# A change to a kernel

A Trainium2 kernel in raw Bass. Each change is traced through the code before it is run; then its result is given, and at the end why.

## The inputs

The reference program's inputs, by name, type and shape:

~~~text
x: float32 [16, 256, 256]
ctx_1024: float32 [16, 256, 256]
g_xattn: float32 [1]
g_ffn: float32 [1]
L0_xattn_W_kv: float32 [512, 256]
L0_xattn_b_kv: float32 [512]
L0_xattn_W_out: float32 [256, 256]
L0_xattn_b_out: float32 [256]
L0_ffn_gate_w: float32 [8, 256]
L0_ffn_w1: float32 [8, 256, 1024]
L0_ffn_w2: float32 [8, 1024, 256]
~~~

## The kernel

This version passes the check below. Parts that the changes do not touch are left out, as marked.

~~~python
from contextlib import ExitStack
import concourse.bass as bass
from concourse import mybir
def flamingo_gated_block_kernel(nc, x, ctx_in, g_xattn, g_ffn, W_kv, b_kv, W_out, b_out, gate_w, w1, w2, out):
    fp32 = mybir.dt.float32
    bf16 = mybir.dt.bfloat16
    f32r = mybir.dt.float32r
    ALU = mybir.AluOpType
    ACT = mybir.ActivationFunctionType
    AX = mybir.AxisListType
    B, T, D = x.shape
    E, _, F = w1.shape
    P = 128
    H = 16
    DK = D // H
    CAP = 2 * T // E
    G = 4
    BG = B // G
    J = T // P
    TG = BG * J
    DC = D // P
    FC = F // P
    EP = E // 2
    HK, HC = 10, 11
    HP = H - min(HK, HC)
    BV = 2
    NR = TG + 2
    EPS = 1e-5
# ... lines 29 to 32 left out
    x2_d = nc.dram_tensor("x2_scratch", [B * J, P, D], fp32).ap()
    Q = 4
    FQ = F // Q
    w1_q = w1.rearrange("e (c p) (q f) -> e q p c f", p=P, q=Q)
    w1x_d = nc.dram_tensor("w1_parts", [E * Q, P, 2, DC, FQ], fp32).ap()
    w2_d = w2.rearrange("e (f p) d -> e p f d", p=P)
    es = ExitStack()
    with es:
        def sb(name, shape, dt=fp32):
            return es.enter_context(nc.sbuf_tensor(name, shape, dt))
        def sb_overlaid(first, second):
            with nc.sbuf_tensor(*first) as one:
                pass
            return one, sb(*second)
        def sem(name):
            return es.enter_context(nc.semaphore(name))
        def sems(name, k):
            return [sem(f"{name}{i}") for i in range(k)]
        ident = sb("ident", [P, P])
        minus_ident = sb("minus_ident", [P, P], f32r)
# ... lines 53 to 59 left out
        woT = sb("woT", [P, DC, D])
        gwT = sb("gwT", [P, DC, E])
        bias_b = sb("bias_b", [3, 3 * D], bf16)
        xt = sb("xt", [P, 4, D])
        ct = sb("ct", [P, 2, D])
        ctT = sb("ctT", [P, DC, P])
        q = sb("q", [P, 2, D])
        kvs = sb("kvs", [P, 2, 2 * D])
        hp1, prod_v = sb_overlaid(("hp1", [P, max(HK, HC) * DK * DK], f32r), ("prod_v", [P, max(HK, HC) * DK * DK], fp32))
        prod_p = sb("prod_p", [P, HP * DK * DK])
        wrow = prod_v[:, 0:6 * D].rearrange("p (a c) -> p a c", c=D)
        bias_row = prod_v[0:1, 6 * D:9 * D]
        gwrow = prod_v[0:E, 9 * D:10 * D]
        bias_pc = prod_p[0:1, :].bitcast(bf16)[:, 0:9 * D].rearrange("o (k n) -> o k n", k=3)
        tree_a = sb("tree_a", [P, HP * DK * 8])
        tree_b = sb("tree_b", [P, HP * DK * 4])
        tree_c = sb("tree_c", [P, HP * DK * 2])
        S = sb("S", [P, H * DK])
        Sc = sb("Sc", [P, H * DK])
        mx = sb("mx", [P, H])
        Ex = sb("Ex", [P, H * DK])
        den = sb("den", [P, H])
        rden = sb("rden", [P, H])
        co = sb("co", [P, D])
        con = sb("con", [P, D])
        coT = sb("coT", [P, DC, P])
        x2 = sb("x2", [P, 2, D])
        st1 = sb("st1", [P, 6])
        st2 = sb("st2", [P, 6])
        mv = sb("mv", [P, 2, 2])
        ve = sb("ve", [P, 2])
        rs = sb("rs", [P, 2])
        xn = sb("xn", [P, 2, D])
        xnh = sb("xnh", [P, TG, D], f32r)
        xnl = sb("xnl", [P, TG, D], f32r)
        xnT = sb("xnT", [P, DC, P])
        lg = sb("lg", [P, J, BG, E])
        lgs = sb("lgs", [P, J, BG, E])
        gmx = sb("gmx", [P, J * BG])
        pe_ = sb("pe_", [P, J, BG, E])
        gsum = sb("gsum", [P, J * BG])
        grec = sb("grec", [P, J * BG])
        pr = sb("pr", [P, J, BG, E])
        work, mask, cum = (prod_v[0:BG * E, T * k:T * (k + 1)] for k in range(3))
        top8 = sb("top8", [BG * E, 8])
        spare = sb("spare", [P, 1])
        posm = sb("posm", [P, T])
        posT = sb("posT", [P, J, BG, E])
        Sel, hT = sb_overlaid(("Sel", [P, BG, J, E, CAP], f32r), ("hT", [P, 2, FC, BG * CAP], fp32))
        xin = sb("xin", [P, 2, DC, E, BG, CAP], f32r)
        GT = sb("GT", [P, BG, EP, T])
        w1in, w1s = sb_overlaid(("w1in", [P, Q, 2, DC, FQ], fp32), ("w1s", [P, Q, 2, DC, FQ], f32r))
        w2l, w2s = sb_overlaid(("w2l", [P, 2, FC, D], f32r), ("w2s", [P, 2, FC, D], fp32))
        w2h = xnh
        hh = [xnl[:, :, :], hp1[:, 0:FC * BG * CAP].rearrange("p (f n) -> p f n", f=FC)]
        hl = Sel[:, :, :, :, :].rearrange("p (x y) j e s -> p x (y j e s)", x=2).rearrange("p x (f n) -> p x f n", f=FC)
        ys = sb("ys", [P, 2, 2, D])
        Y = sb("Y", [P, BG, EP, D])
        Gs = Y[:, :, :, :].rearrange("p b e t -> p b (e t)").rearrange("p b (j e s) -> p b j e s", j=J, e=E)
        w1raw = Y
        xr = sb("xr", [P, 4, D])
        bank = [es.enter_context(nc.psum_tensor(f"bank{i}", [P, 512], fp32)) for i in range(8)]
        KV, S0, S1, HB, YB = bank[0:2], bank[2], bank[3], bank[4:6], bank[6:8]
        XB = HB + [S1]
        CB = HB + YB
        rest_loaded = sem("rest_loaded")
        setup_loaded, setup_b, gates_loaded, gates_tanh = sem("setup_loaded"), sem("setup_b"), sem("gates_loaded"), sem("gates_tanh")
        ident_ready, consts_ready = sem("ident_ready"), sem("consts_ready")
        setup_t, setup_ev = sem("setup_t"), sem("setup_ev")
        bias_rows, bias_step, bias_moved = sem("bias_rows"), sem("bias_step"), sem("bias_moved")
        mv_set, grec_ready = sem("mv_set"), sem("grec_ready")
        x_loaded, c_loaded = sems("x_loaded", 4), sems("c_loaded", 2)
        ctT_psum, ctT_ready, kv_psum, kvs_ready = sem("ctT_psum"), sem("ctT_ready"), sem("kv_psum"), sem("kvs_ready")
        st_x, st_x2, mv_ready, ve_ready, rs_ready = sem("st_x"), sem("st_x2"), sem("mv_ready"), sem("ve_ready"), sem("rs_ready")
        q_ready, xn_ready = sem("q_ready"), sem("xn_ready")
        xnh_ready, xnl_ready = sem("xnh_ready"), sem("xnl_ready")
        prodv_s, prodp_s, tree_s = sem("prodv_s"), sem("prodp_s"), sem("tree_s")
        Sv_done, Sp_done, mx_done, Sc_ready, E_ready, den_done, rden_done = (
            sem("Sv_done"), sem("Sp_done"), sem("mx_done"), sem("Sc_ready"), sem("E_ready"), sem("den_done"), sem("rden_done"))
        cov_done, cop_done, con_ready = sem("cov_done"), sem("cop_done"), sem("con_ready")
        coT_psum, coT_ready, wo_psum, x2_ready, x2_stored = (
            sem("coT_psum"), sem("coT_ready"), sem("wo_psum"), sem("x2_ready"), sems("x2_stored", 2))
        xnT_psum, xnT_ready, lg_psum, lg_ready = sem("xnT_psum"), sem("xnT_ready"), sem("lg_psum"), sem("lg_ready")
        gstep, gexp_ready, pr_ready, prT_psum, work_ready, found8, removed8, mask_ready, cum_ready, posm_ready = (
            sem("gstep"), sem("gexp_ready"), sem("pr_ready"), sem("prT_psum"), sem("work_ready"), sem("found8"),
            sem("removed8"), sem("mask_ready"), sem("cum_ready"), sem("posm_ready"))
        posT_psum, posT_ready, sel_ready = sem("posT_psum"), sem("posT_ready"), sem("sel_ready")
        w2h_ready, w2l_ready, hh_ready, hl_ready = sem("w2h_ready"), sem("w2l_ready"), sem("hh_ready"), sem("hl_ready")
        gs_ready, gsv_ready = sem("gs_ready"), sem("gsv_ready")
        gt_psum, gt_ready, xin_psum, xin_ready = sem("gt_psum"), sem("gt_ready"), sem("xin_psum"), sem("xin_ready")
        w1_loaded, w2_loaded = sems("w1_loaded", Q), sems("w2_loaded", 2)
        raw_loaded, high_made, low_psum, low_made, parts_stored = (
            sems("raw_loaded", Q), sem("high_made"), sem("low_psum"), sem("low_made"), sems("parts_stored", Q))
        minus_ready, w1_ready = sem("minus_ready"), sem("w1_ready")
        h_psum, h_ready, y_psum, y_ready = sem("h_psum"), sem("h_ready"), sem("y_psum"), sem("y_ready")
        y_moved = [sems("y_moved_even", 2), sems("y_moved_odd", 2)]
        comb_psum, fin_ready = sem("comb_psum"), sem("fin_ready")
        xr_loaded, out_stored = sems("xr_loaded", 4), sems("out_stored", 4)
        out_done = sem("out_done")
        block = es.enter_context(nc.Block())
        @block.sync
        def _(sp):
            def load_x(g, i):
                t = g * TG + i
                if not (isinstance(g, int) and g == 0 and i < 4):
                    sp.wait_ge(x2_ready, t - 3)
                sp.dma_start(xt[:, i % 4, :], x_t[bass.ds(t, 1)].rearrange("o p c -> p (o c)")).then_inc(x_loaded[i % 4], 16)
            def load_c(g, i):
                t = g * TG + i
                if not (isinstance(g, int) and g == 0 and i < 2):
                    sp.wait_ge(ctT_psum, t - 1)
                sp.dma_start(ct[:, i % 2, :], c_t[bass.ds(t, 1)].rearrange("o p c -> p (o c)")).then_inc(c_loaded[i % 2], 16)
            def store_x2(g, i, known=False):
                t = g * TG + i
                if not known:
                    sp.wait_ge(x2_ready, t + 1)
                sp.dma_start(x2_d[bass.ds(t, 1)].rearrange("o p c -> p (o c)"), x2[:, i % 2, :]).then_inc(x2_stored[i % 2], 16)
            def load_w1(g, e, k):
                if not (isinstance(g, int) and g == 0 and e == 0):
                    sp.wait_ge(h_psum, Q * (g * E + e - 1) + k + 1)
                sp.dma_start(w1in[:, k], w1x_d[Q * (e % E) + k]).then_inc(w1_loaded[k], 16)
            def load_raw(e, k):
                if e > 0:
                    sp.wait_ge(low_psum, Q * (e - 1) + k + 1)
                sp.dma_start(w1raw[:, k, 0:DC, :], w1_q[e, k]).then_inc(raw_loaded[k], 16)
            def store_parts(e, k):
                sp.wait_ge(low_made, Q * e + k + 1)
                sp.dma_start(w1x_d[Q * e + k], w1s[:, k].bitcast(fp32)).then_inc(parts_stored[k], 16)
            def load_w2(g, e):
                if not (isinstance(g, int) and g == 0 and e < 2):
                    sp.wait_ge(y_psum, 2 * (g * E + e - 1))
                sp.dma_start(w2s[:, e % 2, :, :], w2_d[e % E]).then_inc(w2_loaded[e % 2], 16)
            def move_y(g, e):
                n = g * E + e
                sp.wait_ge(y_ready, 2 * n + 2)
                for beta in range(2):
                    rows = slice(CAP * (e % 2), CAP * (e % 2) + CAP)
                    sp.dma_start(Y[rows, beta:BG:2, e // 2, :], ys[CAP * beta:CAP * beta + CAP, e % 2, :, :]).then_inc(y_moved[e % 2][beta], 16)
            def load_xr(g, i):
                if i >= 4:
                    sp.wait_ge(out_stored[i % 4], 16 * (g + 1))
                sp.dma_start(xr[:, i % 4, :], x2_d[bass.ds(g * TG + i, 1)].rearrange("o p c -> p (o c)")).then_inc(xr_loaded[i % 4], 16)
            def finish(g):
                for i in range(TG):
                    store_out(g, i)
                    if i + 4 < TG:
                        load_xr(g, i + 4)
                sp.wait_ge(out_done, 16 * (TG - 4) * (g + 1))
            def store_out(g, i):
                t = g * TG + i
                sp.wait_ge(fin_ready, t + 1)
                sp.dma_start(o_t[bass.ds(t, 1)].rearrange("o p c -> p (o c)"), xr[:, i % 4, :]).then_inc(out_stored[i] if i < 4 else out_done, 16)
            sp.dma_start(con[0:1, 0:D], b_kv.rearrange("(o a n) -> o a n", o=1, a=2)[:, 0, :]).then_inc(setup_b, 16)
            sp.dma_start(co[0:1, 0:D], b_kv.rearrange("(o a n) -> o a n", o=1, a=2)[:, 1, :]).then_inc(setup_b, 16)
            sp.dma_start(bias_row[0:1, 2 * D:3 * D], b_out.rearrange("(o n) -> o n", o=1)).then_inc(setup_b, 16)
            sp.dma_start(ct[:, 0, :], c_t[0]).then_inc(c_loaded[0], 16)
            for a in range(DC):
                sp.dma_start(wrow[:, 4 + a, :], W_out[P * a:P * (a + 1), :]).then_inc(rest_loaded, 16)
            sp.dma_start(gwrow[:, :], gate_w).then_inc(rest_loaded, 16)
            sp.dma_start(xt[:, 0, :], x_t[0]).then_inc(x_loaded[0], 16)
            sp.dma_start(gates[:, 0:1], g_xattn.rearrange("(a n) -> a n", a=1).broadcast_to([P, 1])).then_inc(gates_loaded, 16)
            sp.dma_start(gates[:, 1:2], g_ffn.rearrange("(a n) -> a n", a=1).broadcast_to([P, 1])).then_inc(gates_loaded, 16)
            load_x(0, 1)
            load_c(0, 1)
            sp.wait_ge(bias_step, 5)
            for k in range(3):
                sp.dma_start(bias_b[k:k + 1, :], bias_pc[0:1, k, :]).then_inc(bias_moved, 16)
            load_x(0, 2)
            for k in range(Q):
                load_raw(0, k)
            for e in range(2):
                load_w2(0, e)
            def slot_loads(g, i):
                if i + 3 < TG:
                    load_x(g, i + 3)
                if i + 2 < TG:
                    load_c(g, i + 2)
            for i in range(TG):
                slot_loads(0, i)
                for k in range(Q):
                    store_parts(i, k)
                    if i + 1 < E:
                        load_raw(i + 1, k)
                if i > 0:
                    store_x2(0, i - 1)
            for stored in parts_stored:
                sp.wait_ge(stored, 16 * E)
# ... lines 247 to 282 left out
        def _(pool):
# ... lines 284 to 297 left out
            def rsqrt(n):
                pool.wait_ge(ve_ready, n + 1)
                pool.tensor_tensor(rs[:, :], ve[:, :], neg_half[:, :], ALU.pow).then_inc(rs_ready, 1)
# ... lines 301 to 316 left out
            def low_xn(g, i):
                pool.wait_ge(xnh_ready, g * TG + i + 1)
                pool.tensor_tensor(xnl[:, i, :], xn[:, i % 2, :], xnh[:, i, :].bitcast(fp32), ALU.subtract).then_inc(xnl_ready, 1)
            def attention(g):
                for i in range(TG):
                    tile_of(g, i)
                    if i > 0:
                        low_xn(g, i - 1)
                rsqrt(NR * g + TG + 1)
                low_xn(g, TG - 1)
            def gated_selection(g):
                for b in range(BG - BV):
                    pool.wait_ge(sel_ready, g * BG + b + 1)
                    for j in range(J):
                        ins = pool.tensor_tensor(Gs[:, b, j], Sel[:, b, j].bitcast(fp32), pr[:, j, b, :].unsqueeze(2).broadcast_to([P, E, CAP]), ALU.mult)
                    ins.then_inc(gs_ready, 1)
            pool.iota(iota1[:, :], pattern=[[1, CAP]], base=1, channel_multiplier=0,
                      allow_small_or_imprecise_dtypes=True).then_inc(consts_ready, 1)
# ... lines 335 to 339 left out
            pool.wait_ge(ident_ready, 2)
            pool.tensor_scalar(minus_ident[:, :], ident[:, :], -1.0, None, ALU.mult).then_inc(minus_ready, 1)
            pool.wait_ge(consts_ready, 2)
            rsqrt(0)
# ... lines 344 to 350 left out
        def _(dve):
            def first(g, i=0):
                return isinstance(g, int) and g == 0 and i == 0
            def wait_apart(sem, value):
                dve.wait_ge(sem, value)
                dve.memset(spare[:, :], 0.0)
            def products(heads, in0, in1, dst, n, done):
                full = [P, heads, DK, DK]
                in0, in1 = in0.unsqueeze(1).broadcast_to(full), in1.unsqueeze(2).broadcast_to(full)
                pv = prod_v[:, 0:heads * DK * DK].rearrange("p (h a b) -> p h a b", a=DK, b=DK)
                dve.tensor_tensor(pv, in0, in1, ALU.mult).then_inc(prodv_s, 1)
                dve.wait_ge(prodv_s, n + 1)
                dve.tensor_reduce(dst, prod_v[:, 0:heads * DK * DK].rearrange("p (r b) -> p r b", b=DK), axis=AX.X, op=ALU.add).then_inc(done, 1)
# ... lines 364 to 379 left out
            def make_q(g, i):
                dve.tensor_scalar(q[:, i % 2, :], xt[:, i % 4, :], mv[:, 0, 0:1], rs[:, 0:1], ALU.subtract, ALU.mult).then_inc(q_ready, 1)
            def make_xn(g, i):
                if i == 0:
                    dve.wait_ge(xin_psum, 2 * DC * BG * g)
                dve.tensor_scalar(xn[:, i % 2, :], x2[:, i % 2, :], mv[:, 1, 0:1], rs[:, 1:2], ALU.subtract, ALU.mult).then_inc(xn_ready, 1)
            def residual(g, i):
                t = g * TG + i
                dve.wait_ge(wo_psum, t + 1)
                if not (isinstance(g, int) and g == 0 and i < 2):
                    dve.wait_ge(x2_stored[i % 2], 16 * (g * (TG // 2) + i // 2))
                dve.scalar_tensor_tensor(x2[:, i % 2, :], S0[:, 0:D], tanh_g[:, 0:1], xt[:, i % 4, :],
                                         ALU.mult, ALU.add).then_inc(x2_ready, 1)
# ... lines 393 to 433 left out
            def first_q(g):
                dve.wait_ge(rs_ready, NR * g + 1)
                make_q(g, 0)
            def end_attention(g):
                residual(g, TG - 1)
                stats(g, None, TG - 1)
                dve.wait_ge(rs_ready, NR * g + NR)
                make_xn(g, TG - 1)
# ... lines 442 to 475 left out
            def last_sum(g, i):
                dve.wait_ge(comb_psum, g * TG + i + 1)
                dve.wait_ge(xr_loaded[i % 4], 16 * (g * (TG // 4) + i // 4) + 16)
                dve.scalar_tensor_tensor(xr[:, i % 4, :], CB[i % 4][:, 0:D], tanh_g[:, 1:2], xr[:, i % 4, :],
                                         ALU.mult, ALU.add).then_inc(fin_ready, 1)
            def selection(g, gl):
# ... lines 482 to 485 left out
                for b in range(BG):
# ... lines 487 to 489 left out
                    for j in range(J):
                        ins = dve.tensor_tensor(Sel[:, b, j], iota1[:, :].unsqueeze(1).broadcast_to([P, E, CAP]),
                                                posT[:, j, b, :].unsqueeze(2).broadcast_to([P, E, CAP]), ALU.is_equal)
                    ins.then_inc(sel_ready, 1)
                if gl is not None:
                    last_sum(gl, 6)
                    last_sum(gl, 7)
            def gated_selection(g):
                dve.wait_ge(sel_ready, BG * (g + 1))
                for b in range(BG - BV, BG):
                    for j in range(J):
                        ins = dve.tensor_tensor(Gs[:, b, j], Sel[:, b, j].bitcast(fp32), pr[:, j, b, :].unsqueeze(2).broadcast_to([P, E, CAP]), ALU.mult)
                    ins.then_inc(gsv_ready, 1)
            def take_GT(g):
                for b in range(BG):
                    for j in range(J):
                        dve.wait_ge(gt_psum, J * (g * BG + b) + j + 1)
                        dve.tensor_copy(GT[:, b, :, P * j:P * (j + 1)], YB[j][:, :].rearrange("p (e t) -> p e t", e=EP)).then_inc(gt_ready, 1)
# ... lines 508 to 524 left out
                            dve.wait_ge(hh_ready, Q * e + k + 1)
                            dve.tensor_tensor(hl[:, e % 2, fs, :], hT[:, e % 2, fs, :], hh[e % 2][:, fs, :].bitcast(fp32), ALU.subtract).then_inc(hl_ready, 1)
            dve.memset(ones_f[:, :], 1.0).then_inc(consts_ready, 1)
            dve.memset(ones_b[:, :], 1.0).then_inc(consts_ready, 1)
            dve.memset(posm[:, :], 0.0).then_inc(consts_ready, 1)
            dve.wait_ge(setup_b, 3 * 16)
            for half, row in enumerate((con, co)):
                src = row[0:1, 0:D].rearrange("o (t d two) -> o two t d", d=DK, two=2)
                hk = H // 2
                dve.tensor_copy(bias_row[0:1, D // 2 * half:D // 2 * (half + 1)].rearrange("o (t d) -> o t d", d=DK), src[:, 0])
                dve.tensor_copy(bias_row[0:1, D:2 * D].rearrange("o (d t) -> o t d", t=H)[:, hk * half:hk * (half + 1), :], src[:, 1]).then_inc(bias_rows, 1)
            dve.wait_ge(bias_rows, 2)
            for k in range(3):
                dve.tensor_copy(bias_pc[0:1, k, :], bias_row[0:1, :]).then_inc(bias_step, 1)
                dve.wait_ge(bias_step, 2 * k + 1)
                if k < 2:
                    dve.tensor_tensor(bias_row[0:1, :], bias_row[0:1, :], bias_pc[0:1, k, :], ALU.subtract).then_inc(bias_step, 1)
                    dve.wait_ge(bias_step, 2 * k + 2)
            dve.memset(mv[:, 1, :], 1.0).then_inc(mv_set, 1)
            dve.wait_ge(mv_set, 1)
            stats(0, 0, None)
            first_q(0)
            dve.wait_ge(gates_tanh, 1)
            for i in range(TG):
                tile_of(0, i)
            end_attention(0)
            gate_softmax(0)
            choose_tokens(0, None)
            selection(0, None)
            with dve.Fori(0, G - 1) as g:
                stats(g + 1, 0, None)
                gated_selection(g)
                first_q(g + 1)
                for i in range(TG):
                    tile_of(g + 1, i)
                end_attention(g + 1)
                gate_softmax(g + 1)
                choose_tokens(g + 1, g)
                selection(g + 1, g)
            gated_selection(G - 1)
            take_GT(G - 1)
            split_experts(G - 1)
            for i in range(TG):
                last_sum(G - 1, i)
        @block.scalar
        def _(act):
            def copy(dst, src, done):
                act.activation(dst, src, ACT.Copy).then_inc(done, 1)
            def take_ctT(g, i):
                act.wait_ge(ctT_psum, g * TG + i + 1)
                copy(ctT[:, :, :].rearrange("p c t -> p (c t)"), S0[:, 0:D], ctT_ready)
            def take_kv(g, i):
                t = g * TG + i
                act.wait_ge(kv_psum, t + 1)
                if not (isinstance(g, int) and g == 0 and i < 2):
                    act.wait_ge(cop_done, t - 1)
                copy(kvs[:, i % 2, :], KV[i % 2][:, :], kvs_ready)
            def exponentials(g, i):
                t = g * TG + i
                act.wait_ge(Sc_ready, t + 1)
                if not (isinstance(g, int) and g == 0 and i == 0):
                    act.wait_ge(cov_done, t)
                    act.wait_ge(cop_done, t)
                act.activation(Ex[:, :], Sc[:, :], ACT.Exp, scale=DK ** -0.5).then_inc(E_ready, 1)
            def take_coT(g, i):
                act.wait_ge(coT_psum, g * TG + i + 1)
                copy(coT[:, :, :].rearrange("p c t -> p (c t)"), S1[:, 0:D], coT_ready)
            def round_xn(g, i):
                act.wait_ge(xn_ready, g * TG + i + 1)
                copy(xnh[:, i, :], xn[:, i % 2, :], xnh_ready)
            def take_xnT(g, i):
                act.wait_ge(xnT_psum, g * TG + i + 1)
                copy(xnT[:, :, :].rearrange("p c t -> p (c t)"), S1[:, 0:D], xnT_ready)
            def take_logits(g, i):
                act.wait_ge(lg_psum, g * TG + i + 1)
                copy(lg[:, i % J, i // J, :], S1[:, D:D + E], lg_ready)
            def gelu(g, e, k):
                act.wait_ge(h_psum, Q * (g * E + e) + k + 1)
                if e < 2 and k == 0:
                    act.wait_ge(gs_ready, (BG - BV) * (g + 1))
                    act.wait_ge(gsv_ready, BV * (g + 1))
                act.activation(hT[:, e % 2, 2 * k:2 * k + 2, :].rearrange("p f n -> p (f n)"), HB[k % 2][:, :], ACT.Gelu).then_inc(h_ready, 1)
            def take_y(g, e, pair):
                n = g * E + e
                act.wait_ge(y_psum, 2 * n + pair + 1)
                if e >= 2:
                    for beta in range(2):
                        act.wait_ge(y_moved[e % 2][beta], 16 * (g * (E // 2) + e // 2))
                copy(ys[:, e % 2, pair, :], YB[pair][:, 0:D], y_ready)
            def take_xin(g, b):
                for m in range(2 * DC):
                    act.wait_ge(xin_psum, 2 * DC * (g * BG + b) + m + 1)
                    copy(xin[:, m // DC, m % DC, :, b, :], XB[(2 * DC * b + m) % 3][:, :].rearrange("p (e s) -> p e s", e=E), xin_ready)
            def type_w1(g, e, k):
                n = g * E + e
                act.wait_ge(w1_loaded[k], 16 * (n + 1))
                copy(w1s[:, k], w1in[:, k], w1_ready)
            def make_high(e, k):
                act.wait_ge(raw_loaded[k], 16 * (e + 1))
                if e > 0:
                    act.wait_ge(parts_stored[k], 16 * e)
                copy(w1s[:, k, 0], w1raw[:, k, 0:DC, :], high_made)
            def take_low(e, k):
                act.wait_ge(low_psum, Q * e + k + 1)
                copy(w1s[:, k, 1], CB[k][:, :].rearrange("p (c f) -> p c f", c=DC), low_made)
            def split_w1(e, ks):
                for k in ks:
                    make_high(e, k)
                for k in ks:
                    take_low(e, k)
            def take_GT(g, b):
                for j in range(J):
                    act.wait_ge(gt_psum, J * (g * BG + b) + j + 1)
                    copy(GT[:, b, :, P * j:P * (j + 1)], YB[j][:, :].rearrange("p (e t) -> p e t", e=EP), gt_ready)
            def begin_experts(g):
                for b in range(BG):
                    take_xin(g, b)
                    if b > 0 and not isinstance(g, int):
                        take_GT(g, b - 1)
            def gate_exp(g):
                act.wait_ge(gstep, 3 * g + 2)
                act.activation(pe_[:, :, :, :].rearrange("p j b e -> p (j b e)"),
                               lgs[:, :, :, :].rearrange("p j b e -> p (j b e)"), ACT.Exp).then_inc(gexp_ready, 1)
            def slots(ga, gf):
                for s in range(TG):
                    if ga is not None and s + 1 < TG:
                        take_ctT(ga, s + 1)
                    if gf is not None and s == 0:
                        type_w1(gf, 0, 2)
                        type_w1(gf, 0, 3)
                        if ga is not None:
                            exponentials(ga, 0)
                    if gf is not None:
                        gelu(gf, s, 0)
                        gelu(gf, s, 1)
                        if s == 0 and ga is not None:
                            take_GT(gf, BG - 1)
                        if s > 0:
                            type_w1(gf, s, 2)
                    if ga is not None and s > 0:
                        take_coT(ga, s - 1)
                    if ga is not None and s + 1 < TG:
                        take_kv(ga, s + 1)
                    if gf is not None and s > 0:
                        type_w1(gf, s, 3)
                    if gf is None:
                        split_w1(s, (0, 1))
                    if ga is not None and (gf is None or s > 0):
                        exponentials(ga, s)
                    if gf is None:
                        split_w1(s, (2, 3))
                    if ga is not None and s > 0:
                        round_xn(ga, s - 1)
                    if gf is not None and s > 0:
                        take_y(gf, s - 1, 0)
                    if gf is not None:
                        gelu(gf, s, 2)
                        gelu(gf, s, 3)
                        if ga is not None or s + 1 < E:
                            type_w1(gf, s + 1, 0)
                    if ga is not None and s > 0:
                        take_xnT(ga, s - 1)
                    if gf is not None and s > 0:
                        take_y(gf, s - 1, 1)
                    if ga is not None and s > 0:
                        take_logits(ga, s - 1)
                    if gf is not None and (ga is not None or s + 1 < E):
                        type_w1(gf, s + 1, 1)
                if ga is not None:
                    take_coT(ga, TG - 1)
                if gf is not None:
                    take_y(gf, E - 1, 0)
                if ga is not None:
                    round_xn(ga, TG - 1)
                    take_xnT(ga, TG - 1)
                    take_logits(ga, TG - 1)
                    gate_exp(ga)
                if gf is not None:
                    take_y(gf, E - 1, 1)
            def first_loads(g):
                for i in range(2):
                    act.dma_start(ct[:, i, :], c_t[bass.ds(g * TG + i, 1)].rearrange("o p c -> p (o c)")).then_inc(c_loaded[i], 16)
                for i in range(3):
                    act.dma_start(xt[:, i, :], x_t[bass.ds(g * TG + i, 1)].rearrange("o p c -> p (o c)")).then_inc(x_loaded[i], 16)
            for a in range(DC):
                rows = W_kv[2 * P * a:2 * P * (a + 1), :].rearrange("(n two) c -> two n c", two=2)
                for kv in range(2):
                    act.dma_start(wrow[:, 2 * kv + a, :], rows[kv]).then_inc(setup_loaded, 16)
            take_ctT(0, 0)
            for c in range(DC):
                act.wait_ge(setup_t, c + 1)
                src = bank[4 + 2 * c]
                act.activation(wkvT[:, c, 0:D], src[:, 0:D], ACT.Copy)
                act.activation(wkvT[:, c, D:2 * D].rearrange("p (d t) -> p t d", t=H),
                               src[:, D:2 * D].rearrange("p (t d) -> p t d", d=DK), ACT.Copy).then_inc(setup_ev, 1)
            for c in range(DC):
                act.wait_ge(setup_t, DC + c + 1)
                src = bank[5 + 2 * c]
                act.activation(woT[:, c, :], src[:, 0:D], ACT.Copy)
                act.activation(gwT[:, c, :], src[:, D:D + E], ACT.Copy).then_inc(setup_ev, 1)
            act.wait_ge(gates_loaded, 2 * 16)
            act.activation(tanh_g[:, :], gates[:, :], ACT.Tanh).then_inc(gates_tanh, 1)
            take_kv(0, 0)
            slots(0, None)
            for k in range(2):
                type_w1(0, 0, k)
            with act.Fori(0, G - 1) as g:
                first_loads(g + 1)
                take_ctT(g + 1, 0)
                take_kv(g + 1, 0)
                begin_experts(g)
                slots(g + 1, g)
            begin_experts(G - 1)
            slots(None, G - 1)
        @block.tensor
        def _(pe):
            def transposes(dst, src, n):
                for c in range(n):
                    ins = pe.transpose(dst[:, P * c:P * (c + 1)], src[:, P * c:P * (c + 1)], ident[:, :])
                return ins
            def ctx_transposes(g, i):
                t = g * TG + i
                pe.wait_ge(c_loaded[i % 2], 16 * (g * (TG // 2) + i // 2) + 16)
                if i == 0 and not isinstance(g, int):
                    pe.wait_ge(posT_ready, g)
                transposes(S0, ct[:, i % 2, :], DC).then_inc(ctT_psum, 1)
            def project_kv(g, i):
                t = g * TG + i
                pe.wait_ge(ctT_ready, t + 1)
                if not (isinstance(g, int) and g == 0 and i < 2):
                    pe.wait_ge(cov_done, t - 1)
                for c in range(DC):
                    pe.matmul(KV[i % 2][:, :], ctT[:, c, :], wkvT[:, c, :], start=(c == 0), stop=False)
                if isinstance(g, int) and i == 0:
                    pe.wait_ge(bias_moved, 3 * 16)
                pe.matmul(KV[i % 2][:, :], ones_b[:, :], bias_b[:, 0:2 * D], start=False, stop=True).then_inc(kv_psum, 1)
            def co_transposes(g, i):
                t = g * TG + i
                pe.wait_ge(con_ready, t + 1)
                if i == 0 and not isinstance(g, int):
                    pe.wait_ge(work_ready, g)
                if i > 0:
                    pe.wait_ge(lg_ready, t)
                transposes(S1, con[:, :], DC).then_inc(coT_psum, 1)
            def project_out(g, i):
                pe.wait_ge(coT_ready, g * TG + i + 1)
                for c in range(DC):
                    pe.matmul(S0[:, 0:D], coT[:, c, :], woT[:, c, :], start=(c == 0), stop=False)
                pe.matmul(S0[:, 0:D], ones_b[:, :], bias_b[:, 2 * D:3 * D], start=False, stop=True).then_inc(wo_psum, 1)
            def xn_transposes(g, i):
                pe.wait_ge(xn_ready, g * TG + i + 1)
                transposes(S1, xn[:, i % 2, :], DC).then_inc(xnT_psum, 1)
            def logits(g, i):
                pe.wait_ge(xnT_ready, g * TG + i + 1)
                for c in range(DC):
                    ins = pe.matmul(S1[:, D:D + E], xnT[:, c, :], gwT[:, c, :], start=(c == 0), stop=(c == DC - 1))
                ins.then_inc(lg_psum, 1)
            def hidden(g, e, k):
                n = g * E + e
                pe.wait_ge(w1_ready, Q * n + k + 1)
                if e == 0 and k < 2:
                    pe.wait_ge(xin_ready, 2 * DC * BG * (g + 1))
                else:
                    pe.wait_ge(h_ready, 4 * n + k - 1)
                terms = [(c, w, x_) for c in range(DC) for w, x_ in ((0, 0), (0, 1), (1, 0))]
                for f in range(2):
                    for m, (c, w, x_) in enumerate(terms):
                        ins = pe.matmul(HB[k % 2][:, D * f:D * (f + 1)], w1s[:, k, w, c, P * f:P * (f + 1)],
                                        xin[:, x_, c, e, :, :].rearrange("p b s -> p (b s)"), start=(m == 0), stop=(m == len(terms) - 1))
                ins.then_inc(h_psum, 1)
            def outputs(g, e, pair):
                n = g * E + e
                last = isinstance(g, int)
                if pair == 0 and not last:
                    pe.wait_ge(w2_loaded[e % 2], 16 * (g * (E // 2) + e // 2) + 16)
                    pe.wait_ge(h_ready, 4 * n + 4)
                if pair == 0 and last:
                    pe.wait_ge(hl_ready, Q * (e + 1))
                if e == 0:
                    pe.wait_ge(gt_ready, J * BG * (g + 1))
                else:
                    pe.wait_ge(y_ready, 2 * (n - 1) + pair + 1)
                cols = slice(P * pair, P * (pair + 1))
                for f in range(FC):
                    if not last:
                        ins = pe.matmul(YB[pair][:, 0:D], hT[:, e % 2, f, cols], w2s[:, e % 2, f, :],
                                        start=(f == 0), stop=(f == FC - 1))
                        continue
                    if pair == 0 and f % (FC // 2) == 0:
                        pe.wait_ge(w2l_ready, 2 * e + f // (FC // 2) + 1)
                    pe.matmul(YB[pair][:, 0:D], hh[e % 2][:, f, cols], w2h[:, f, :], start=(f == 0), stop=False)
                    pe.matmul(YB[pair][:, 0:D], hh[e % 2][:, f, cols], w2l[:, e % 2, f, :], start=False, stop=False)
                    ins = pe.matmul(YB[pair][:, 0:D], hl[:, e % 2, f, cols], w2h[:, f, :], start=False, stop=(f == FC - 1))
                ins.then_inc(y_psum, 1)
            def gather(g, b):
                n = g * BG + b
                if b == 0:
                    pe.wait_ge(xnl_ready, TG * (g + 1))
                pe.wait_ge(sel_ready, g * BG + max(b, 2) + 1)
                for m in range(2 * DC):
                    if b > 0 or m >= 3:
                        pe.wait_ge(xin_ready, 2 * DC * n + m - 2)
                    part, c = (xnh, xnl)[m // DC], m % DC
                    for j in range(J):
                        ins = pe.matmul(XB[(2 * DC * b + m) % 3][:, :], part[:, J * b + j, P * c:P * (c + 1)],
                                        Sel[:, b, j, :, :].rearrange("p e s -> p (e s)"), start=(j == 0), stop=(j == J - 1))
                    ins.then_inc(xin_psum, 1)
            def gate_transposes(g, b):
                n = g * BG + b
                if b == 0:
                    pe.wait_ge(gsv_ready, BV * g + 1)
                if b < BG - BV:
                    pe.wait_ge(gs_ready, (BG - BV) * g + b + 1)
                else:
                    pe.wait_ge(gsv_ready, BV * g + b - (BG - BV) + 1)
                for j in range(J):
                    if b > 0:
                        pe.wait_ge(gt_ready, J * (n - 1) + j + 1)
                    transposes(YB[j], Gs[:, b, j, :, :].rearrange("p e s -> p (e s)"), EP).then_inc(gt_psum, 1)
            def begin_experts(g):
                for b in range(BG):
                    gather(g, b)
                    if b > 0:
                        gate_transposes(g, b - 1)
            def combine(g, i, pairs=range(EP)):
                b, j = i // J, i % J
                if i == 0:
                    for moved in y_moved[0] + y_moved[1]:
                        pe.wait_ge(moved, 16 * ((E // 2) * g + pairs[-1] + 1))
                if i == 2:
                    pe.wait_ge(y_ready, 2 * E * (g + 1))
                if i >= 4:
                    pe.wait_ge(fin_ready, TG * g + i - 3)
                for ep in pairs:
                    ins = pe.matmul(CB[i % 4][:, 0:D], GT[:, b, ep, P * j:P * (j + 1)], Y[:, b, ep, :],
                                    start=(ep == 0), stop=(ep == EP - 1))
                if ep == EP - 1:
                    ins.then_inc(comb_psum, 1)
            def low_part(e, k):
                pe.wait_ge(high_made, Q * e + k + 1)
                if e > 0:
                    pe.wait_ge(low_made, Q * (e - 1) + k + 1)
                pe.matmul(CB[k][:, :], ident[:, :], w1raw[:, k, 0:DC, :].rearrange("p c f -> p (c f)"), start=True, stop=False)
                pe.matmul(CB[k][:, :], minus_ident[:, :], w1s[:, k, 0].rearrange("p c f -> p (c f)"),
                          start=False, stop=True).then_inc(low_psum, 1)
            def begin_combine(g):
                for i in range(2):
                    combine(g, i, range(0, EP - 1))
                for i in range(2):
                    combine(g, i, range(EP - 1, EP))
            def slots(ga, gf):
                for s in range(TG):
                    if ga is not None and s + 1 < TG:
                        ctx_transposes(ga, s + 1)
                    if gf is not None:
                        hidden(gf, s, 0)
                        hidden(gf, s, 1)
                        if s == 0:
                            gate_transposes(gf, BG - 1)
                    if ga is not None and s > 0:
                        co_transposes(ga, s - 1)
                    if ga is not None and s + 1 < TG:
                        project_kv(ga, s + 1)
                    if ga is not None and s > 0:
                        project_out(ga, s - 1)
                    if gf is None:
                        for k in range(Q):
                            low_part(s, k)
                    if gf is not None and s > 0:
                        outputs(gf, s - 1, 0)
                    if gf is not None:
                        hidden(gf, s, 2)
                        hidden(gf, s, 3)
                    if ga is not None and s > 0:
                        xn_transposes(ga, s - 1)
                    if gf is not None and s > 0:
                        outputs(gf, s - 1, 1)
                    if ga is not None and s > 0:
                        logits(ga, s - 1)
            def end_attention(g, gf):
# ... lines 905 to 913 left out
                for j in range(J):
                    ins = pe.transpose(S1[0:BG * E, P * j:P * (j + 1)], pr[:, j, :, :].rearrange("p b e -> p (b e)"), ident[:, :])
                ins.then_inc(prT_psum, 1)
                if gf is not None:
                    begin_combine(gf)
# ... lines 919 to 924 left out
            def position_transposes(g):
                pe.wait_ge(posm_ready, g + 1)
                for j in range(J):
                    ins = pe.transpose(S0[:, P * j:P * (j + 1)], posm[:, P * j:P * (j + 1)], ident[:, :])
                ins.then_inc(posT_psum, 1)
            pe.wait_ge(ident_ready, 2)
            ctx_transposes(0, 0)
            pe.wait_ge(setup_loaded, 4 * 16)
            for c in range(DC):
                for a in range(4):
                    ins = pe.transpose(bank[4 + 2 * c][:, P * a:P * (a + 1)], wrow[:, a, P * c:P * (c + 1)], ident[:, :])
                ins.then_inc(setup_t, 1)
            pe.wait_ge(rest_loaded, 3 * 16)
            for c in range(DC):
# ... lines 939 to 944 left out
            pe.wait_ge(setup_ev, 2 * DC)
            pe.wait_ge(minus_ready, 1)
            slots(0, None)
            end_attention(0, None)
# ... lines 949 to 961 left out
_INS = ['x', 'ctx_1024', 'g_xattn', 'g_ffn', 'L0_xattn_W_kv', 'L0_xattn_b_kv', 'L0_xattn_W_out', 'L0_xattn_b_out',
        'L0_ffn_gate_w', 'L0_ffn_w1', 'L0_ffn_w2']
_OUTS = [((16, 256, 256), 'float32')]
def kernel(**inputs):
# ... lines 966 to 971 left out
    for name in _INS:
        a = _np.ascontiguousarray(inputs[name])
        arrays[f"in_{name}_dram"] = a
        args.append(nc.dram_tensor(f"in_{name}_dram", a.shape, _mybir.dt.from_np(a.dtype), kind="ExternalInput").ap())
    for i, (shape, dtype) in enumerate(_OUTS):
        dt = _mybir.dt.from_np(_np.dtype(dtype))
        args.append(nc.dram_tensor(f"out_{i}_dram", shape, dt, kind="ExternalOutput").ap())
# ... lines 979 to 983 left out
~~~

## The check

Each version is built for the chip and then run in the instruction-level simulator with its race detector on. The run must end, and the outputs must be finite and agree with the reference within bounds. A version can fail by a data race, a semaphore race, a deadlock, NaN or inf, wrong values, a read of memory that it has not written, or a refusal by the build. The simulator fills memory that was never written with NaN and refuses most reads of bytes that still belong to an earlier tile.

## Change 1, to the kernel above

~~~diff
--- before.py
+++ after.py
@@ -150,7 +150,7 @@
         w1_loaded, w2_loaded = sems("w1_loaded", Q), sems("w2_loaded", 2)
         raw_loaded, high_made, low_psum, low_made, parts_stored = (
             sems("raw_loaded", Q), sem("high_made"), sem("low_psum"), sem("low_made"), sems("parts_stored", Q))
-        minus_ready, w1_ready = sem("minus_ready"), sem("w1_ready")
+        minus_ready = sem("minus_ready")
         h_psum, h_ready, y_psum, y_ready = sem("h_psum"), sem("h_ready"), sem("y_psum"), sem("y_ready")
         y_moved = [sems("y_moved_even", 2), sems("y_moved_odd", 2)]
         comb_psum, fin_ready = sem("comb_psum"), sem("fin_ready")
@@ -615,10 +615,6 @@
                 for m in range(2 * DC):
                     act.wait_ge(xin_psum, 2 * DC * (g * BG + b) + m + 1)
                     copy(xin[:, m // DC, m % DC, :, b, :], XB[(2 * DC * b + m) % 3][:, :].rearrange("p (e s) -> p e s", e=E), xin_ready)
-            def type_w1(g, e, k):
-                n = g * E + e
-                act.wait_ge(w1_loaded[k], 16 * (n + 1))
-                copy(w1s[:, k], w1in[:, k], w1_ready)
             def make_high(e, k):
                 act.wait_ge(raw_loaded[k], 16 * (e + 1))
                 if e > 0:
@@ -650,8 +646,6 @@
                     if ga is not None and s + 1 < TG:
                         take_ctT(ga, s + 1)
                     if gf is not None and s == 0:
-                        type_w1(gf, 0, 2)
-                        type_w1(gf, 0, 3)
                         if ga is not None:
                             exponentials(ga, 0)
                     if gf is not None:
@@ -659,14 +653,10 @@
                         gelu(gf, s, 1)
                         if s == 0 and ga is not None:
                             take_GT(gf, BG - 1)
-                        if s > 0:
-                            type_w1(gf, s, 2)
                     if ga is not None and s > 0:
                         take_coT(ga, s - 1)
                     if ga is not None and s + 1 < TG:
                         take_kv(ga, s + 1)
-                    if gf is not None and s > 0:
-                        type_w1(gf, s, 3)
                     if gf is None:
                         split_w1(s, (0, 1))
                     if ga is not None and (gf is None or s > 0):
@@ -680,16 +670,12 @@
                     if gf is not None:
                         gelu(gf, s, 2)
                         gelu(gf, s, 3)
-                        if ga is not None or s + 1 < E:
-                            type_w1(gf, s + 1, 0)
                     if ga is not None and s > 0:
                         take_xnT(ga, s - 1)
                     if gf is not None and s > 0:
                         take_y(gf, s - 1, 1)
                     if ga is not None and s > 0:
                         take_logits(ga, s - 1)
-                    if gf is not None and (ga is not None or s + 1 < E):
-                        type_w1(gf, s + 1, 1)
                 if ga is not None:
                     take_coT(ga, TG - 1)
                 if gf is not None:
@@ -726,8 +712,6 @@
             act.activation(tanh_g[:, :], gates[:, :], ACT.Tanh).then_inc(gates_tanh, 1)
             take_kv(0, 0)
             slots(0, None)
-            for k in range(2):
-                type_w1(0, 0, k)
             with act.Fori(0, G - 1) as g:
                 first_loads(g + 1)
                 take_ctT(g + 1, 0)
@@ -781,7 +765,7 @@
                 ins.then_inc(lg_psum, 1)
             def hidden(g, e, k):
                 n = g * E + e
-                pe.wait_ge(w1_ready, Q * n + k + 1)
+                pe.wait_ge(w1_loaded[k], 16 * (n + 1))
                 if e == 0 and k < 2:
                     pe.wait_ge(xin_ready, 2 * DC * BG * (g + 1))
                 else:
~~~

### Trace

1. The hunks in order.
- Hunk 1 drops the semaphore `w1_ready`.
- Hunk 2 drops `type_w1`, the ScalarE copy from `w1in[:, k]` to `w1s[:, k]`.
- Hunks 3 to 5 drop its calls in the ScalarE `slots`: k = 2, 3 at s = 0; k = 2, 3 at s > 0; k = 0, 1 of the next expert.
- Hunk 6 drops the two calls before ScalarE's `Fori`.
- Hunk 7 makes `hidden` wait on `w1_loaded[k]` at 16 * (n + 1) instead of `w1_ready`.

2. Memory. `w1in, w1s = sb_overlaid(...)` enters and leaves the context of the first tensor, then allocates the second. Both have shape [P, Q, 2, DC, FQ] and 4-byte elements. With D = 256 (from `_OUTS`), DC = 2. Equal shapes give equal offsets, so `w1in[:, k]` and `w1s[:, k]` name the same bytes, provided the freed place is taken by the next allocation, which is what the helper is built for. The removed copy therefore ran in place. No space changes.

3. Are the right values in those bytes when `hidden` reads them? `store_parts` sends `w1s[:, k].bitcast(fp32)` to `w1x_d[Q * e + k]`. Part 0 was written by `make_high` through an f32r output, part 1 by `take_low` through an f32r output. `load_w1` brings the same block back with `w1x_d[Q * (e % E) + k]`. Both sides are fp32, so no DMA cast takes place. The bytes are already rounded values, and another Copy into f32r should leave them unchanged. Numerically the copy is redundant.

4. Does the new wait count match? The old `type_w1` waited for `w1_loaded[k]` at 16 * (n + 1), with n = g * E + e. The new wait has the same value. For g = 0, e = 0 it is 16; for e = 1 it is 32. With TG = 8 slots and one expert per slot, E = 8, so g = 2, e = 3 gives n = 19 and 320; the last, n = 31, gives 512. Each k has its own semaphore. A full multiple of 16 means landed data by the Trainium skill's DMA page, provided only one load per semaphore is in flight.

5. Is only one in flight? `load_w1(g, e, k)` waits for `h_psum` at Q * (g * E + e - 1) + k + 1, which is the increment of `hidden` for the previous expert and the same k. That increment is attached to the last matmul, after TensorE has passed its wait on `w1_loaded[k]`. So load n + 1 cannot begin before wait n is met and its reads have ended. For n = 1, k = 2 the threshold is 3, the third hidden of expert 0. No increment from a later load can help meet an earlier wait. The load call sites fall in omitted lines, but their count fed the same thresholds before.

6. First load against the setup. SyncE waits `for stored in parts_stored: sp.wait_ge(stored, 16 * E)`. Each store waited for `low_made`, which follows `low_psum`, which follows TensorE's reads of `w1s[:, k, 0]`. Hence all setup writers and readers of `w1s` are finished before a load that comes after this wait, as the printed order suggests. The new TensorE reads follow the load's own semaphore.

7. Did ScalarE lose an order it relied on? Its writes after the removed calls were looked at.
- `gelu` waits for `h_psum`.
- `take_y` waits for `y_psum` and, for e >= 2, for `y_moved`.
- `take_xin` waits for `xin_psum`, whose gather comes after the previous group's `hidden` in TensorE's program.
- `first_loads(1)` writes `ct` slots 0 and 1; `take_ctT` for the last tiles has waited for the transposes that read them. It also writes `xt` slots 0 to 2, last used by tiles 4 to 6; `take_logits(0, 7)` came through `xnT_psum` and `xn_ready`, after VectorE's residuals.

None of these rests on `w1_loaded`.

8. PSUM banks. `hidden` writes `HB[k % 2]`. Its second wait remains: `h_ready` at 4n + k - 1, or `xin_ready` at e = 0, k < 2. For n = 0, k = 2 it needs `h_ready` 1, so gelu of k = 0 has read HB[0]. For n = 1, k = 0 it needs 3, gelu of k = 2. For n = 1, k = 1 it needs 4. At n = 0, k = 0 and 1, `xin_ready` at 2 * DC * BG * (g + 1) covers the copies out of XB. The earlier start of TensorE does not touch a bank still being read.

9. Could the shorter chain deadlock? TensorE at n waits for load n; SyncE at n waits for TensorE at n - 1. ScalarE is no longer in that cycle, so an edge is gone and none was added that points back. The two `type_w1` calls before ScalarE's loop carried no increment except `w1_ready`, whose printed waiter is replaced.

10. Legality of the operand. The matmul still takes `w1s[:, k, w, c, ...]` in f32r and `xin` in f32r, unchanged. What changes is the producer: the last writer of the bytes is now a DMA through the fp32 name `w1in`. Would a build check on rounded producers object? Under the name `w1s` the writers are `make_high` and `take_low`, both f32r. A check by tensor name is satisfied; one that follows addresses would not be. The Trainium skill does not say which, so this remains a risk toward H.

11. Would the simulator see the read as another tile's data? Both names are fixed allocations over the same bytes. `w1in` has already left its context when the loads write and ScalarE reads it, and this holds after `w1s` had written there, so a rule that the newest allocation alone owns the bytes is not what is applied. The bytes are written before the read, so no NaN fill remains. A tracker of the last writer's name would refuse it; nothing printed shows one for raw allocations. This is a smaller risk toward G.

12. Weighing. Values, counts, bank reuse and reload order close. The riskiest new access is TensorE's f32r read of `w1s` straight after a DMA into `w1in`. It is closed for order by `pe.wait_ge(w1_loaded[k], 16 * (n + 1))`, and for value by the rounded bytes stored from `w1s`. The rounded-producer check is the main doubt. The forecast is a pass, with moderate confidence.

Verdict before the run: it passes the check (chance of passing: 63 in 100).

### Result

The version read memory that it had not written, or went out of bounds.

~~~text
RuntimeError: Attempt to read data for sbuf tensor w1s (id: 64) accessed memory that's potentially conflicting with
  - w1in (line 44, 
~~~

## Trying a fix

Step 11 names this refusal as its smaller risk: the read of `w1s` (id 64) is `hidden`'s, and the conflicting `w1in` (line 44, where the message is cut) is `load_w1`'s destination. The DMA must write under the name `w1s`, keeping `type_w1` out.

~~~diff
--- before.py
+++ after.py
@@ -178,5 +178,5 @@
                 if not (isinstance(g, int) and g == 0 and e == 0):
                     sp.wait_ge(h_psum, Q * (g * E + e - 1) + k + 1)
-                sp.dma_start(w1in[:, k], w1x_d[Q * (e % E) + k]).then_inc(w1_loaded[k], 16)
+                sp.dma_start(w1s[:, k].bitcast(fp32), w1x_d[Q * (e % E) + k]).then_inc(w1_loaded[k], 16)
             def load_raw(e, k):
                 if e > 0:
~~~

The load and the matmuls now share the name `w1s`, so the conflict with `w1in` should go. The `bitcast(fp32)` mirrors `store_parts` and avoids a cast on SyncE. Addresses, counts and waits stay as they are. The new risk is a build check that wants every writer of an f32r matmul operand to write f32r, since this DMA is now an fp32 writer of `w1s`; that doubt is considerable. Chance of passing: 62 in 100.

The patched version passed the check.

The run confirms that the refusal is gone and that no check on rounded producers stops the fp32 write into `w1s`; the patched version was not run on a chip. "The DMA must write under the name `w1s`" is too strong: what is needed is one name for the last write and the read. The patch only quiets the check: the same bytes move under the same waits. It gives up nothing, but leaves `w1in` without a printed use.

## Why change 1 failed

The deciding rule comes from the check's text, a refused read of bytes still held by another tile, and from the message: ownership goes by tensor name and last write. The patch bears this out, since it differs only in the name and the dtype view of the load's destination. Before the change, `copy(w1s[:, k], w1in[:, k], w1_ready)` read the bytes under the loader's name and wrote them again under the reader's. By the code a chip would not be harmed: the address is the same, `pe.wait_ge(w1_loaded[k], 16 * (n + 1))` waits for the full count, and the stored block was already rounded. That the calls of `load_w1` come after SyncE's wait on `parts_stored` rests on left-out lines.

The trace in hindsight. Step 11 went wrong. It raised the right question and closed it with "nothing printed shows one for raw allocations", an absence of a rule, although the check states that bytes of an earlier tile are refused. Its facts excluded only ownership by newest allocation. Step 12 then closed the new read for order and value alone and carried the error into its forecast of a pass. Ownership by last writer's name fits the same facts, since each tensor is rewritten under its own name before it is read. That an in-place copy of identical values existed at all, under the name `type_w1`, was a hint at its purpose; step 3 called it redundant in value, which holds, but did not ask why it stood there. Step 12 ranked the rounded-producer check as the main doubt; the message is not that refusal, and the patched version passes with a DMA into `w1s` through an fp32 bitcast. Step 7's `xt` reuse and the counts in steps 4, 5 and 8 hold.

To carry over. When a change removes an in-place copy between two overlaid tensors, or moves a write or a read from one name to the other, check that each later read uses the name under which the bytes were last written; equal addresses and a correct semaphore do not satisfy this simulator.
